# A change to a kernel

A Trainium2 kernel in raw Bass. Each change is traced through the code before it is run; then its result is given, and at the end why.

## The inputs

From the reference program:

~~~python
kernel_name = 'mk_gnn_ffn_d4_gnn_r32_be2b57'
~~~

The reference program's inputs, by name, type and shape:

~~~text
x: float32 [625, 768]
src: int32 [20000]
dst: int32 [20000]
L0_gnn_W1s: float32 [768, 768]
L0_gnn_b1s: float32 [768]
L0_gnn_W1d: float32 [768, 768]
L0_gnn_b1d: float32 [768]
L0_gnn_attn1: float32 [8, 96]
L0_gnn_ln1_w: float32 [768]
L0_gnn_ln1_b: float32 [768]
L0_gnn_Wos: float32 [768, 768]
L0_gnn_bos: float32 [768]
L0_gnn_Wod: float32 [768, 768]
L0_gnn_bod: float32 [768]
L0_gnn_attno: float32 [1, 768]
L0_gnn_lno_w: float32 [768]
L0_gnn_lno_b: float32 [768]
L0_ffn_router_w: float32 [768, 8]
L0_ffn_router_b: float32 [8]
L0_ffn_w1: float32 [8, 768, 3072]
L0_ffn_b1: float32 [8, 3072]
L0_ffn_w2: float32 [8, 3072, 768]
L0_ffn_b2: float32 [8, 768]
L1_gnn_W1: float32 [1024, 768]
L1_gnn_att_src1: float32 [8, 128]
L1_gnn_att_dst1: float32 [8, 128]
L1_gnn_b1: float32 [1024]
L1_gnn_W2: float32 [768, 1024]
L1_gnn_att_src2: float32 [1, 768]
L1_gnn_att_dst2: float32 [1, 768]
L1_gnn_b2: float32 [768]
L1_ffn_w_in: float32 [128, 768]
L1_ffn_g_in: float32 [768]
L1_ffn_w_out: float32 [768, 64]
L1_ffn_g_out: float32 [64]
L2_gnn_W: float32 [768, 768]
L2_gnn_b: float32 [768]
L2_ffn_gate_w: float32 [768, 6]
L2_ffn_gate_b: float32 [6]
L2_ffn_w1: float32 [6, 768, 96]
L2_ffn_b1: float32 [6, 96]
L2_ffn_w2: float32 [6, 96, 768]
L2_ffn_b2: float32 [6, 768]
L3_gnn_W1: float32 [768, 768]
L3_gnn_a_src1: float32 [4, 192]
L3_gnn_a_dst1: float32 [4, 192]
L3_gnn_b1: float32 [768]
L3_gnn_W2: float32 [768, 768]
L3_gnn_a_src2: float32 [4, 192]
L3_gnn_a_dst2: float32 [4, 192]
L3_gnn_b2: float32 [768]
L3_ffn_router_w: float32 [8, 768]
L3_ffn_router_b: float32 [8]
L3_ffn_expert_w: float32 [8, 768, 768]
L3_ffn_expert_b: float32 [8, 768]
~~~

## The kernel

This version passes the check below. Parts that the changes do not touch are left out, as marked.

~~~python
from contextlib import ExitStack
import numpy as np
import concourse.bass as bass
from concourse import mybir
F32 = mybir.dt.float32
BF16 = mybir.dt.bfloat16
F16 = mybir.dt.float16
F32R = mybir.dt.float32r
I32 = mybir.dt.int32
U32 = mybir.dt.uint32
ACT = mybir.ActivationFunctionType
ALU = mybir.AluOpType
AX_X = mybir.AxisListType.X
P = 128
SPLIT = 112
N = 625
R = 125
T = N // R
D = 768
KD = D // P
E = 20000
ET = -(-E // P)
EU = 8
CH = 16
HA = 392
ES = (E + T * (P - 1)) // P
NB = 16
GW = D + 8
FF = 3072
FC = 2
NG = FF // (P * FC)
G1 = KD * FC * P + FC
# ... lines 33 to 39 stand in the diff
G3 = KD // 2 * D
HALF = 313
HALVES = ((0, HALF), (HALF, N))
NEGBIG = -1.0e30
TINY = 1.0e-16
LN_EPS = 1.0e-5
ROUND = 12582912.0
def count_segments():
    out = []
    for c in range(T):
        a, end = c * N, (c + 1) * N
        while a < end:
            b = min(end, (a // 512 + 1) * 512)
            out.append((c, a, b, a % 512 == 0))
            a = b
    return out
HEADS = [
    dict(h=8, c=96, kind="table"),
    dict(h=1, c=768, kind="table"),
    dict(h=8, c=128, kind="gat"),
    dict(h=1, c=768, kind="gat"),
    dict(h=1, c=768, kind="average"),
    dict(h=4, c=192, kind="gat"),
    dict(h=4, c=192, kind="gat"),
# ... lines 64 to 69 left out
TR_CHUNKS = [6, 6, 6, 6, 8, 6, 6, 6, 6, 6, 6]
# ... lines 71 to 82 left out
    if n == 0:
        return lambda s: (s % 8, s // 8)
    return lambda s: (s // T, s % T)
def units_before(n, kinds):
    return sum(T * s["h"] for s in HEADS[:n] if s["kind"] in kinds)
def build(nc, ins, out):
    ctx = ExitStack()
    with ctx:
        def sb(name, shape, dt=F32):
            return ctx.enter_context(nc.sbuf_tensor(name, shape, dt))
        def sem(name):
            return ctx.enter_context(nc.semaphore(name))
        def wait(eng, s, value):
            if isinstance(value, int) and value <= 0:
# ... lines 97 to 106 stand in the diff
        with ExitStack() as early:
            w1s = early.enter_context(nc.sbuf_tensor("w1s", [P, 2, 2, G2], F32R))
            w2s = early.enter_context(nc.sbuf_tensor("w2s", [P, 2, 2, G2], F32R))
            hid2 = early.enter_context(nc.sbuf_tensor("hid2", [P, 2, 2, FC * TU], F32R))
            urowsT2 = early.enter_context(nc.sbuf_tensor("urowsT2", [P, 2, KD * TU], F32R))
        with ExitStack() as early:
            XT2 = early.enter_context(nc.sbuf_tensor("XT2", [P, 2, KD, NP], F32R))
            w3s = early.enter_context(nc.sbuf_tensor("w3s", [P, 4, 2, G3], F32R))
        WB = sb("WB", [P, 2 * 6144])
        O = sb("O", [P, T, 1024])
        F = sb("F", [P, T, 1024])
        PB = sb("PB", [P, 3840])
        X = sb("X", [R, T, D])
        XN = sb("XN", [P, T, D])
        XT = sb("XT", [P, 8, N])
        C = sb("C", [P, T, N])
        NEG = sb("NEG", [P, T, N])
        W = sb("W", [P, 4, N])
        PT = sb("PT", [P, 2, T, R])
        idx = sb("idx", [P, 2 * ES], I32)
# ... lines 127 to 132 stand in the diff
        AT = sb("AT", [8, T, R])
        iota8 = sb("iota8", [P, 8])
        stats = sb("stats", [R, T, 2, 6])
        mv = sb("mv", [R, T, 2])
        var = sb("var", [R, T])
        rstd = sb("rstd", [R, T])
        mhalf = sb("mhalf", [R, T])
        tile_at = sb("tile_at", [P, ES + 1], F16)
        a_s = sb("a_s", [R, T, 8])
        a_d = sb("a_d", [R, T, 8])
        mx = sb("mx", [R, 4])
        nmx = sb("nmx", [R, 4])
        den = sb("den", [R, 4])
        rden = sb("rden", [R, 8])
# ... lines 147 to 149 left out
        dots = sb("dots", [P, EU, 8])
        lgr = sb("lgr", [P, EU, 8])
# ... lines 152 to 165 left out
        before = sb("before", [R, R])
# ... lines 167 to 191 left out
                        for k in range(3)]
        spread = Wz[:, 1200:1200 + T * ET].rearrange("p (b t) -> p b t", b=T)
        tile_of, place_in, src1, dst1 = [F[:, k, GW:GW + ET] for k in range(4)]
        qgap = [F[:, k, GW + 160:GW + 224].bitcast(F16) for k in range(2)]
        ohq = [(O if b < 15 else F)[:, b % 15 // 3 if b < 15 else 4, GW + 64 * (b % 3):GW + 64 * (b % 3) + 64].bitcast(F16)
               for b in range(NB)]
        ohv = [(Wz[:, 1024 + ES * b:1024 + ES * (b + 1)] if b < 9 else PTz[:, ES * (b - 9):ES * (b - 8)]).bitcast(F16)
               for b in range(NB)]
        oht = [O[:, k, GW:GW + 63].bitcast(BF16) for k in range(4)]
        ohs = [Wz[:, 320 * k:320 * k + (N + 1) // 2].bitcast(BF16) for k in range(4)]
        tails = [F[:, k, GW + 232:GW + 240] for k in range(4)]
        gs = [WB[:, u * GW:(u + 1) * GW] for u in range(EU)]
        attx = WB[:, EU * GW:(EU + 1) * GW]
        ohT = [WB[0:R, (EU + 1) * GW + P * b:(EU + 1) * GW + P * (b + 1)] for b in range(2)]
# ... lines 206 to 213 stand in the diff
        uw3 = [C[:, :, :].rearrange("p t n -> p (t n)")[:, 0:G3], NEG[:, :, :].rearrange("p t n -> p (t n)")[:, 0:G3]]
        hidT = WB[0:64, 3072:3072 + N].rearrange("p (t n) -> p t n", t=T)
        uout = Fz[:, 0:SU * D].rearrange("p (s d) -> p s d", s=SU)
        urows = Fz[:, SU * D:2 * SU * D].rearrange("p (s d) -> p s d", s=SU)
        hid = Fz[:, 2 * SU * D:2 * SU * D + 2 * FC * TU].rearrange("p (u n) -> p u n", u=2)
        uw1 = [XN[:, :, :].rearrange("p t d -> p (t d)")[:, G1 * u:G1 * (u + 1)] for u in range(2)]
        uw2 = [PB[:, G2 * u:G2 * (u + 1)] for u in range(2)]
        yT = XTz[:, 0:KD * TU].rearrange("p (k n) -> p k n", k=KD)
        picked = [PB[:, 0:T * D].rearrange("p (t d) -> p t d", t=T), O[:, :, 0:D]]
        def mask(of=None):
            return (of or NEG)[0:R, :, :].rearrange("p t n -> p (t n)")
        def par(slot, width, w=None):
            return PB[0:R, slot * width:slot * width + (w or width)]
        PS = ctx.enter_context(nc.psum_tensor("PS", [P, 8, 512], F32))
# ... lines 228 to 241 left out
        s_pm = sem("edges_moved")
        s_sorted = sem("sorted_edges_ready")
        s_idt = sem("targets_turned")
        s_idc = sem("targets_copied")
        s_seed = sem("sum_banks_opened")
        s_idw = sem("turned_targets_stored")
        s_idb = [sem(f"target_spread{b}_loaded") for b in range(2)]
        s_rem = sem("rest_of_counts_added")
        s_ca = sem("first_columns_copied")
        s_za = sem("first_columns_added")
        s_wa = sem("first_columns_weighed")
        s_tt = sem("turned_onehots_ready")
        s_zp = sem("target_rows_added")
# ... lines 255 to 261 stand in the diff
        s_cnt = sem("counts_ready")
        s_link = sem("vector_link")
        s_mh = sem("minus_half_ready")
        s_var = sem("variances_ready")
        s_rstd = sem("rstds_ready")
        s_mom = sem("row_variances_ready")
        s_root = sem("row_rstds_ready")
        s_rows = sem("rows_ready")
        s_trp = sem("transposed_in_psum")
        s_trc = sem("transposed_copied")
        s_par = sem("params_loaded")
        s_pfree = sem("params_used")
        s_wl = [sem(f"linear_weights{u}") for u in range(2)]
        s_linp = sem("linear_in_psum")
        s_line = sem("linear_evacuated")
        s_frow = sem("table_rows_ready")
        s_tab = sem("tables_written")
        s_gat = [sem(f"rows_gathered{u}") for u in range(EU)]
        s_gc = sem("source_rows_copied")
        s_ng = sem("node_gaps_ready")
        s_ohs = sem("source_onehots_ready")
        s_mul = sem("edge_products_ready")
# ... lines 284 to 290 stand in the diff
        s_ast = sem("terms_copied")
        s_bc = sem("source_terms_broadcast")
        s_many = sem("counts_above_zero_ready")
        s_ln = sem("logarithms_ready")
        s_v = sem("edge_terms_ready")
        s_lm = sem("masked_logits_ready")
        s_e = sem("exps_ready")
        s_p = sem("weights_ready")
        s_tp = sem("weights_transposed")
        s_pt = sem("weights_copied")
        s_op = sem("sums_in_psum")
        s_out = sem("sums_evacuated")
        s_neg = sem("negative_parts_ready")
        s_elu = sem("elu_exps_ready")
# ... lines 305 to 386 left out
        def _(sp):
            def in_two(out, rows, sem):
                for a, b in ((0, SPLIT), (SPLIT, R)):
                    sp.dma_start(out(a, b), rows(a, b)).then_inc(sem, 16)
            def params(g):
                wait(sp, s_pfree, g)
                width, names = PARAMS[g]
                for k, name in enumerate(names):
                    n = ins[name].shape[1]
                    sp.dma_start(PB[:, k * width:k * width + n], ins[name].to_broadcast([P, n]))\
                      .then_inc(s_par, 16)
            def fill_tables():
                sp.wait_ge(s_zero, 1)
                zeros = NEG[:, :, :].rearrange("p t n -> p (t n)")
                flat8 = logits8[0:N * N].rearrange("n h -> (n h)").rearrange("(a p c) -> a p c", a=8, p=R)
                for a, b in ((0, SPLIT), (SPLIT, R)):
# ... lines 403 to 412 stand in the diff
                for c in range(chunks):
                    q = g * chunks + c
                    if c >= 2:
                        sp.wait_ge(s_tt, ES * g + CH * (c - 1))
                    a, b = CH * c, min(CH * (c + 1), ES)
                    sp.dma_start(spread_ids[q % 2][:, 0:(b - a) * P],
                                 targets[a:b].rearrange("(o t) p -> o (t p)", o=1).to_broadcast([P, (b - a) * P]))\
                      .then_inc(s_idb[q % 2], 16)
            def linear_weights(n):
                k, width, _ = LINEARS[n]
                sp.dma_start(wlin[n % 2][:, 0:k * width], ins[LIN_W[n]]).then_inc(s_wl[n % 2], 16)
            def router(n):
                if n:
                    sp.wait_ge(s_mixp, T * n)
# ... lines 427 to 430 left out
            sp.dma_start(idx[:, 0:2 * ET], ins["edges"].rearrange("p t k -> p (t k)")).then_inc(s_idx, 16)
            sp.dma_start(iota, ins["iota"]).then_inc(s_idx, 16)
            sp.dma_start(ident[:], ins["ident"]).then_inc(s_idx, 16)
            in_two(lambda a, b: X[a:b], lambda a, b: ins["x"].rearrange("(t p) d -> p t d", p=R)[a:b], s_x)
# ... lines 435 to 438 left out
            for g in range(2):
# ... lines 440 to 442 left out
                else:
                    sp.wait_ge(s_out, units_before(g, ("table",)))
                    linear_weights(2)
                    linear_weights(3)
                for t in range(T):
                    sp.wait_ge(s_frow, T * 2 * g + t + 1)
                    in_two(lambda a, b: src_rows[t * R + a:t * R + b, :], lambda a, b: F[a:b, t, 0:GW], s_tab)
                if g == 0:
                    sp.wait_ge(s_idc, 1)
                    sp.dma_start(targets[0:P], idT[:, 0, :]).then_inc(s_idw, 16)
                    sp.dma_start(targets[P:ES], idT[0:ES - P, 1, :]).then_inc(s_idw, 16)
                    sp.wait_ge(s_idw, 32)
                spread_targets(g)
                if g == 0:
                    for k in range(2):
                        sp.wait_ge(s_sc[k], 16 * ((ES + 1 - k) // 2))
                    for t in range(T):
                        if t >= 2:
                            sp.wait_ge(s_lm, 8 * (t - 1))
# ... lines 462 to 471 stand in the diff
                first_load(g, expert)
            def first_load(g, expert):
                sp.dma_start(uw1[g % 2], ins["L0_ffn_w1"][bass.ds(expert * NG + g, 1)]
                             .rearrange("o p n -> p (o n)")).then_inc(s_w1[g % 2], 16)
            def second_weights(u, g, expert):
                wait(sp, s_lo2, u * NG + g - 1)
                sp.dma_start(uw2[g % 2], ins["L0_ffn_w2"][bass.ds(expert * NG + g, 1)]
                             .rearrange("o p n -> p (o n)")).then_inc(s_w2[g % 2], 16)
            def unit_loads(u):
                sp.wait_ge(s_ut, u * (KD // 2) + KD // 2)
                sp.dma_start(urows, slot_rows.rearrange("(u s p) d -> u p s d", s=SU, p=P)[bass.ds(u + 1, 1)]
                             .rearrange("o p s d -> p (o s) d")).then_inc(s_ux, 16)
                this = sp.value_load(uexp[0:1, bass.ds(u, 1)], min_val=0, max_val=7)
                then = sp.value_load(uexp[0:1, bass.ds(u + 1, 1)], min_val=0, max_val=7)
# ... lines 486 to 494 left out
            sp.wait_ge(s_plan, 2)
            units = sp.value_load(nunits[0:1, 0:1], min_val=1, max_val=NU)
            expert = sp.value_load(uexp[0:1, 0:1], min_val=0, max_val=7)
            sp.wait_ge(s_scr, 16 * 2 * T)
            sp.dma_start(urows, slot_rows[0:TU].rearrange("(s p) d -> p s d", s=SU)).then_inc(s_ux, 16)
            first_load(0, expert)
            second_weights(0, 0, expert)
            first_load(1, expert)
            unit_loads(0)
            def units_from(u):
                with sp.If(units > u):
                    unit_loads(u)
                    if u + 1 < NU:
# ... lines 508 to 514 stand in the diff
            params(2)
            params(3)
            sp.wait_ge(s_sec, 3)
            params(4)
            sp.dma_start(WB[:, 0:768], ins["L1_ffn_w_in"]).then_inc(s_bw, 16)
            sp.dma_start(WB[0:64, 768:1536], ins["L1_ffn_w_out"]).then_inc(s_bw, 16)
            sp.wait_ge(s_sec, 4)
            params(5)
            linear_weights(6)
            sp.wait_ge(s_sec, 5)
            router(1)
            sp.dma_start(WB[:, 0:3456], ins["L2_ffn_w1"]).then_inc(s_m2w, 16)
            sp.dma_start(WB[0:96, 3456:3456 + 4608], ins["L2_ffn_w2"]).then_inc(s_m2w, 16)
            sp.dma_start(WB[0:96, 8064:8070], ins["L2_ffn_b1"]).then_inc(s_m2w, 16)
# ... lines 529 to 544 left out
            in_two(lambda a, b: rows[a:b], lambda a, b: X[a:b], s_store)
            sp.wait_ge(s_store, 32)
        @block.gpsimd
        def _(pool):
            norms = [n for n in range(ROOTS) if n not in NOT_NORMS]
            def root(n, t):
                pool.wait_ge(s_mom, root_count(n, t))
                pool.tensor_tensor(rstd[:, t:t + 1], var[:, t:t + 1], mhalf[:, t:t + 1], ALU.pow).then_inc(s_root, 1)
            def rsqrt(n):
                if n in norms:
                    for t in range(T):
                        root(n, t)
                else:
                    pool.wait_ge(s_var, NOT_NORMS.index(n) + 1)
                    pool.tensor_tensor(degr[:] if n == 9 else rstd[:], degv[:] if n == 9 else var[:], mhalf[:], ALU.pow)\
                        .then_inc(s_rstd, 1)
            LAG = 6
            def gathers(i):
                u = i % EU
                pool.indirect_dma_start(
                    out=gs[u], out_offset=None, in_=src_rows,
                    in_offset=bass.IndirectOffsetOnAxis(ap=source[:, i:i + 1], axis=0)).then_inc(s_gat[u], 16)
            def scatter(i, g):
                pool.wait_ge(s_lg, ES * g + i + 1)
                if g == 0:
                    wait(pool, s_sc[i % 2], 16 * (i // 2))
# ... lines 571 to 577 stand in the diff
            def edges(g):
                pool.wait_ge(s_tab, 32 * T * (g + 1))
                pool.wait_ge(s_line, 4 * T * (g + 1))
                if g == 0:
                    pool.wait_ge(s_sorted, 1)
                for i in range(ES + LAG):
                    if i < ES:
                        gathers(i)
                    if g == 0 and i == LAG:
                        pool.wait_ge(s_zeroed, LOGITS0)
                    if i >= LAG:
                        scatter(i - LAG, g)
            pool.memset(NEG[:], 0.0).then_inc(s_zero, 1)
# ... lines 591 to 605 stand in the diff
                root(3, t)
            pool.wait_ge(s_zslots, SLOTS0)
            pool.wait_ge(s_slots, 1)
            for k in range(2):
                for t in range(T):
                    pool.indirect_dma_start(
                        out=slot_rows, out_offset=bass.IndirectOffsetOnAxis(ap=slots[:, k, t:t + 1], axis=0),
                        in_=XN[0:R, t, :], in_offset=None).then_inc(s_scr, 16)
            pool.wait_ge(s_plan, 2)
            units = pool.value_load(nunits[0:1, 0:1], min_val=1, max_val=NU)
            def unit_store(u):
                pool.wait_ge(s_uy, u * SU + SU)
                pool.dma_start(slot_outs.rearrange("(u s p) d -> u p s d", s=SU, p=P)[bass.ds(u, 1)]
                               .rearrange("o p s d -> p (o s) d"), uout).then_inc(s_us, 16)
# ... lines 620 to 628 left out
            for t in range(T):
                for k in range(2):
                    pool.indirect_dma_start(
                        out=picked[k][0:R, t, :], out_offset=None, in_=slot_outs,
                        in_offset=bass.IndirectOffsetOnAxis(ap=slots[:, k, t:t + 1], axis=0)).then_inc(s_gat[t], 16)
            for n in range(4, ROOTS):
                rsqrt(n)
        @block.tensor
        def _(pe):
# ... lines 638 to 648 left out
            def turn_targets():
                pe.wait_ge(s_sorted, 1)
                pe.transpose(PS[:, 1, 0:P], idf[:, 1, 0:P], ident[:])
                pe.transpose(PS[0:ES - P, 1, P:2 * P], idf[:, 1, P:ES], ident[:]).then_inc(s_idt, 1)
            def block(i):
                return pe.value_load(chunk[0:1, i:i + 1], min_val=0, max_val=T - 1)
            def first_edges():
                pe.wait_ge(s_line, 2 * T * 2)
                pe.wait_ge(s_zero, 1)
                for bank in (2, 3, 4, 5, 6, 7, 0, 1):
                    if bank == 1:
                        pe.wait_ge(s_idc, 1)
                    mm = pe.matmul(PS[:, bank, :], NEG[:, 0, 0:P], iota[:, 0:512], start=True, stop=False,
# ... lines 662 to 702 left out
            def transpose_rows(n, src):
                per = TR_CHUNKS[n] // 2
                for t in range(T):
                    pe.wait_ge(s_rows, T * n + t + 1)
                    for half in range(2):
                        g = 2 * T * n + 2 * t + half
                        wait(pe, s_trc, g - 3)
                        for k in range(per):
                            kk = half * per + k
                            tr = pe.transpose(PS[:, g % 4, k * R:(k + 1) * R],
                                              src[0:R, t, kk * P:(kk + 1) * P], ident[0:R, 0:R])
                        tr.then_inc(s_trp, 1)
            def linear(n, between=None):
# ... lines 716 to 718 left out
                pe.wait_ge(s_wl[n % 2], 16 * (n // 2 + 1))
# ... lines 720 to 730 left out
            def attend(n):
                h, c, kind = HEADS[n]["h"], HEADS[n]["c"], HEADS[n]["kind"]
                soft = units_before(n, ("table", "gat"))
                gat = units_before(n, ("gat",))
                every = units_before(n, ("table", "gat", "average"))
                gats = sum(s["kind"] == "gat" for s in HEADS[:n])
                heads = sum(s["h"] for s in HEADS[:n] if s["kind"] == "gat")
# ... lines 738 to 745 left out
                def turn(s):
                    t = place(s)[1]
                    if kind == "average":
                        src = C[0:R, t, :]
                    else:
                        pe.wait_ge(s_e, soft + s + 1)
                        src = W[0:R, s % 4, :]
                    wait(pe, s_pt, every + s - 1)
                    for b in range(T):
                        tr = pe.transpose(PSz[0:R, 1024 * (1 + s % 2) + b * P:1024 * (1 + s % 2) + b * P + R],
                                          src[:, b * R:(b + 1) * R], ident[0:R, 0:R])
# ... lines 757 to 771 left out
                if kind == "gat":
# ... lines 773 to 778 left out
                for s in range(units):
                    if kind == "gat" and place(s)[1] == T - 1 and place(s)[0] + 1 < h:
# ... lines 781 to 808 left out
            def expert_out(done, t, u, lhs, rhs, last_u=None):
                wait(pe, s_md, done - 1)
# ... lines 811 to 912 left out
            def mixture1():
                w1 = WB[:, 0:3456].rearrange("p (e k f) -> p e k f", e=6, k=KD)
                w2 = WB[0:96, 3456:3456 + 4608].rearrange("p (e d) -> p e d", e=6)
                hT = Oz[0:96, 0:2 * N].rearrange("p (u n) -> p u n", u=2)
                pe.wait_ge(s_m2w, 48)
                for e in range(6):
                    for hf, (a, b) in enumerate(HALVES):
# ... lines 920 to 929 left out
            def mixture2():
                def two_experts(j):
                    for u in range(2):
                        pe.wait_ge(s_l3, j * 4 + 2 * u + 2)
                        for t in range(T):
                            d = u * T + t
                            wait(pe, s_md, MB3 + d + j * (2 * T) - 1)
                            for half in range(2):
                                for k in range(KD):
                                    for n, (a, b) in enumerate(((0, 0), (0, 1), (1, 0))):
# ... lines 940 to 949 left out
            def bit_layer():
                w1 = WB[:, 0:768].rearrange("p (k o) -> p k o", k=KD)
# ... lines 952 to 966 left out
                for t in range(T):
                    wait(pe, s_badd, t - 1)
                    for half in range(2):
                        mm = pe.matmul(PS[0:R, 4 * (t % 2) + 2 + half, 0:384], hidT[:, t, :],
                                       WB[0:64, 768 + half * 384:768 + (half + 1) * 384], start=True, stop=True)
# ... lines 972 to 1021 left out
        def _(act):
            def transpose_rows(n):
                per = TR_CHUNKS[n] // 2
                for t in range(T):
                    for half in range(2):
                        g = 2 * T * n + 2 * t + half
                        act.wait_ge(s_trp, g + 1)
                        act.copy(XT[:, half * per:(half + 1) * per, t * R:(t + 1) * R],
                                 PS[:, g % 4, 0:per * R].rearrange("p (k n) -> p k n", k=per)).then_inc(s_trc, 1)
# ... lines 1031 to 1048 left out
            def source_gap(i):
                act.activation(sgap, iota16, ACT.Abs, bias=idf[:, 0, i:i + 1], scale=-1.0).then_inc(s_ng, 1)
# ... lines 1051 to 1054 left out
            def first_edges():
# ... lines 1056 to 1061 left out
                for i in range(ES):
                    u = i % EU
                    act.wait_ge(s_gat[u], 16 * (i // EU + 1))
# ... lines 1065 to 1075 left out
            def second_edges():
                act.wait_ge(s_seed, 2)
                for i in range(ES):
                    u = i % EU
                    act.wait_ge(s_gat[u], 16 * ((ES - u + EU - 1) // EU + i // EU + 1))
# ... lines 1081 to 1085 left out
            def attend(n):
                h, kind = HEADS[n]["h"], HEADS[n]["kind"]
                soft = units_before(n, ("table", "gat"))
                every = units_before(n, ("table", "gat", "average"))
                gats = sum(s["kind"] == "gat" for s in HEADS[:n])
                heads = sum(s["h"] for s in HEADS[:n] if s["kind"] == "gat")
                units = T * h
                place = unit_place(n)
                if kind == "gat":
# ... lines 1095 to 1097 left out
                for s in range(units + 2):
                    if kind == "gat" and s < units:
# ... lines 1100 to 1104 left out
                    if kind != "average" and 1 <= s <= units:
# ... lines 1106 to 1195 left out
            def mixture1():
                hT = Oz[0:96, 0:2 * N].rearrange("p (u n) -> p u n", u=2)
                act.wait_ge(s_m2w, 48)
                for e in range(6):
                    wait(act, s_mb, T * (e - 1))
                    for hf, (a, b) in enumerate(HALVES):
                        q = 2 * e + hf
                        act.wait_ge(s_ma, q + 1)
                        act.activation(hT[:, e % 2, a:b], PS[0:96, q % 4, 0:b - a], ACT.Gelu,
                                       bias=WB[0:96, 8064 + e:8065 + e]).then_inc(s_mg, 1)
# ... lines 1206 to 1223 left out
            def bit_layer():
                act.wait_ge(s_bw, 32)
                act.wait_ge(s_bclr, 1)
                act.activation(WB[:, 1536:2304], WB[:, 0:768], ACT.Abs, accum_out=ws[:, 0:1])
                act.activation(WB[0:64, 2304:3072], WB[0:64, 768:1536], ACT.Abs, accum_out=ws[0:64, 1:2])\
# ... lines 1229 to 1276 left out
        def _(dve):
            linked = [0]
            def link(ins):
                linked[0] += 1
                ins.then_inc(s_link, 1)
                dve.wait_ge(s_link, linked[0])
# ... lines 1283 to 1287 left out
            def moments(t, src):
                for half in range(2):
                    ins = dve.bn_stats(stats[:, t, half, :], src[0:R, t, half * 384:(half + 1) * 384])
# ... lines 1291 to 1293 left out
            def layer_norm(n, src, dst, tr=None, w=None, b=None, width=D, measured=False):
                ahead = 2
                for t in range(0 if measured else ahead):
                    moments(t, src)
                for t in range(T):
                    if not measured and t + ahead < T:
                        moments(t + ahead, src)
                    dve.wait_ge(s_root, root_count(n, t))
                    if w is None:
                        ins = dve.tensor_scalar(rows(t, dst), rows(t, src), mv[:, t, 0:1], rstd[:, t:t + 1],
                                                ALU.subtract, ALU.mult)
                    else:
                        link(dve.scalar_tensor_tensor(out=rows(t, dst), in0=rows(t, src), scalar=mv[:, t, 0:1],
                                                      in1=w, op0=ALU.subtract, op1=ALU.mult))
                        ins = dve.scalar_tensor_tensor(out=rows(t, dst), in0=rows(t, dst), scalar=rstd[:, t:t + 1],
                                                       in1=b, op0=ALU.mult, op1=ALU.add)
                    if tr is not None:
                        ins.then_inc(s_rows, 1)
                if tr is None:
                    link(ins)
            def rank_edges():
                dve.tensor_copy(idf[:, 0, 0:ET], given[:, :, 0])
                link(dve.tensor_copy(idf[:, 1, 0:ET], given[:, :, 1]))
                for a in range(E - (ET - 1) * P, P, 32):
                    ins = dve.memset(idf[a:a + 32, :, ET - 1:ET], -1.0)
                dve.tensor_tensor_reduce(out=earlier, in0=ident[:], in1=iota[:, 0:P], scale=1.0, scalar=0.0,
                                         op0=ALU.mult, op1=ALU.add, accum_out=node[:])
                dve.memset(iota16[:, N:N + 1], -2.0)
                dve.tensor_copy(tile_at[:].rearrange("p (k b) -> p b k", b=2),
# ... lines 1323 to 1328 stand in the diff
                dve.tensor_tensor(inb[:, T - 2], ge[:, T - 2], inb[:, T - 1], ALU.subtract)
                link(dve.tensor_tensor(inb[:, 0:T - 2], ge[:, 0:T - 2], ge[:, 1:T - 1], ALU.subtract))
                old, new, shift = inb, run, 1
                while shift < ET:
                    dve.tensor_copy(new[:, :, 0:shift], old[:, :, 0:shift])
                    link(dve.tensor_tensor(new[:, :, shift:ET], old[:, :, shift:ET], old[:, :, 0:ET - shift], ALU.add))
                    old, new, shift = new, ge if new is run else run, 2 * shift
                dve.tensor_copy(tally[:, 0, 0:T], old[:, :, ET - 1]).then_inc(s_rowt, 1)
                units, end, start, base = [tally[:, k, 0:T] for k in range(1, 5)]
                dve.wait_ge(s_roff, 1)
                link(dve.tensor_scalar(units, PS[:, 7, 8:8 + T], 63.5, 1.0 / P, ALU.add, ALU.mult))
                link(dve.tensor_scalar(units, units, ROUND, None, ALU.add))
                link(dve.tensor_scalar(units, units, ROUND, None, ALU.subtract))
                link(dve.tensor_copy(end[:, 0:1], units[:, 0:1]))
# ... lines 1343 to 1345 left out
                link(dve.scalar_tensor_tensor(out=base, in0=start, scalar=float(P), in1=PS[:, 7, 0:T],
# ... lines 1347 to 1356 left out
                dve.tensor_scalar(src1, idf[:, 0, 0:ET], 1.0, None, ALU.add)
                dve.tensor_scalar(dst1, idf[:, 1, 0:ET], 1.0, None, ALU.add)
                link(dve.scalar_tensor_tensor(out=place_in, in0=tile_of, scalar=-float(P), in1=place_in,
# ... lines 1360 to 1364 left out
                link(dve.tensor_scalar(chunkf, tile_at[:, 0:ES], end[:, 0:1], None, ALU.is_ge))
                for b in range(1, T - 1):
                    link(dve.scalar_tensor_tensor(out=chunkf, in0=tile_at[:, 0:ES], scalar=end[:, b:b + 1], in1=chunkf,
                                                  op0=ALU.is_ge, op1=ALU.add))
                link(dve.tensor_copy(chunk, chunkf))
            def edge_values(a, b):
                for t in range(a, min(b, ET)):
                    wait(dve, s_pm, t - NB + 1)
                    dve.tensor_scalar(ohv[t % NB][:, 0:ES], tile_at[:, 0:ES], tile_of[:, t:t + 1], dst1[:, t:t + 1],
                                      ALU.is_equal, ALU.mult)
                    dve.tensor_scalar(ohv[t % NB][:, ES:2 * ES], tile_at[:, 0:ES], tile_of[:, t:t + 1],
                                      src1[:, t:t + 1], ALU.is_equal, ALU.mult).then_inc(s_val, 1)
            def sorted_edges():
                keyf, pad, inside = [F[:, k, GW:GW + ES] for k in range(3)]
# ... lines 1379 to 1385 stand in the diff
                dve.tensor_copy(source, inside)
                link(dve.tensor_tensor(keyf, keyf, pad, ALU.add))
                dve.tensor_copy(key[:], keyf)
                dve.scalar_tensor_tensor(out=idf[:, 1, :], in0=chunkf, scalar=-float(R), in1=idf[:, 1, :],
                                         op0=ALU.mult, op1=ALU.add).then_inc(s_sorted, 1)
                dve.wait_ge(s_sorted, 1)
            def count_onehots(i):
                wait(dve, s_ohu, i - 3)
                ins = dve.tensor_scalar(oht[i % 4][:, 0:R], iota16[:, 0:R], idf[:, 1, i:i + 1], None, ALU.is_equal)
                if i % 2 == 0:
                    ins = dve.tensor_scalar(ohs[i % 4], iota16, idf[:, 0, i:i + 1], None, ALU.is_equal)
                ins.then_inc(s_oh, 1)
# ... lines 1398 to 1403 stand in the diff
            def mask_start():
                dve.tensor_scalar(mask(), mask(C), 1.0, None, ALU.max).then_inc(s_many, 1)
            def mask_end(n):
                off = (Oz if n else XTz)[0:R, 0:T * N]
                link(dve.tensor_scalar(off, mask(C), 0.5, NEGBIG, ALU.is_lt, ALU.mult))
                dve.wait_ge(s_ln, n + 1)
                link(dve.tensor_tensor(mask(), mask(), off, ALU.add))
            def edge_rows(n, g, side, between=None):
                buf = (F, O)[side]
                for t in range(T):
                    for half in range(2):
                        q = 2 * T * n + 2 * t + half
                        dve.wait_ge(s_linp, q + 1)
                        dve.tensor_tensor(buf[0:R, t, half * 384:(half + 1) * 384], PS[0:R, 4 + q % 4, 0:384],
# ... lines 1418 to 1429 left out
            def turned_onehot(g, i):
# ... lines 1431 to 1435 left out
                dve.tensor_scalar(ohT[i % 2], spread_ids[q % 2][0:R, i % CH * P:(i % CH + 1) * P], node[0:R], None,
                                  ALU.is_equal).then_inc(s_tt, 1)
            def first_edges():
                def weigh_first(i):
                    dve.wait_ge(s_za, i + 1)
                    u = i % EU
                    dve.scalar_tensor_tensor(out=gs[u][:, 0:HA], in0=zA, scalar=0.0, in1=attx[:, 0:HA],
                                             op0=ALU.max, op1=ALU.mult).then_inc(s_wa, 1)
                def weigh_last(i):
                    dve.wait_ge(s_zp, i + 1)
                    u = i % EU
# ... lines 1447 to 1449 left out
                def head_sums(i):
                    u = i % EU
# ... lines 1452 to 1454 left out
                def finish(i):
                    u = i % EU
# ... lines 1457 to 1463 left out
                    count_onehots(i)
                    turned_onehot(0, i)
                for i in range(ES):
                    weigh_first(i)
                    if i:
                        head_sums(i - 1)
                    if i + 2 < ES:
                        count_onehots(i + 2)
                    weigh_last(i)
                    if i + 2 < ES:
                        turned_onehot(0, i + 2)
                    if i:
                        finish(i - 1)
                head_sums(ES - 1)
# ... lines 1478 to 1484 stand in the diff
                    return ap.rearrange("p (a c) -> p a c", a=2)
                def weigh(i):
                    u = i % EU
                    dve.wait_ge(s_zp, ES + i + 1)
                    dve.scalar_tensor_tensor(out=halves(gs[u]), in0=zw[i % 4], scalar=0.0, in1=halves(attx),
                                             op0=ALU.max, op1=ALU.mult, accum_out=dots[:, u, 0:1]).then_inc(s_hd, 1)
                def finish(i):
                    u = i % EU
                    dve.wait_ge(s_hd, ES + i + 1)
                    wait(dve, s_alt[u % 2], 16 * (i // 2 - 3))
                    dve.scalar_tensor_tensor(out=lgr[:, u, 0:1], in0=dots[:, u, 0:1], scalar=0.8,
                                             in1=zw[i % 4][:, 1, D - GW // 2:D - GW // 2 + 1],
                                             op0=ALU.mult, op1=ALU.add).then_inc(s_lg, 1)
                dve.memset(attx[:, D:GW], 0.0)
# ... lines 1499 to 1508 left out
            def attend(n, onto_x=False, settled=None):
                h, c, kind = HEADS[n]["h"], HEADS[n]["c"], HEADS[n]["kind"]
                soft = units_before(n, ("table", "gat"))
                gat = units_before(n, ("gat",))
                every = units_before(n, ("table", "gat", "average"))
                units = T * h
                place = unit_place(n)
                def front(s):
                    head, t = place(s)
                    r = s % 4
                    w = W[0:R, r, :]
                    if kind == "gat":
                        dve.wait_ge(s_v, gat + s + 1)
                        link(dve.scalar_tensor_tensor(out=w, in0=w, scalar=0.2, in1=w, op0=ALU.mult, op1=ALU.max))
                        src = w
                    else:
                        wait(dve, s_tp, every + s - 3)
                        if n == 0:
# ... lines 1527 to 1535 stand in the diff
                def back(s):
                    r = s % 4
                    dve.wait_ge(s_e, soft + s + 1)
                    link(dve.tensor_scalar(rden[:, s % 8:s % 8 + 1], den[:, r:r + 1], TINY, None, ALU.add))
                    dve.reciprocal(rden[:, s % 8:s % 8 + 1], rden[:, s % 8:s % 8 + 1]).then_inc(s_p, 1)
                def evacuate(s):
                    head, t = place(s)
                    dve.wait_ge(s_op, every + s + 1)
                    if kind == "average":
                        scale = dinv[:, t:t + 1]
                    else:
                        dve.wait_ge(s_p, soft + s + 1)
                        scale = rden[:, s % 8:s % 8 + 1]
                    to = X if onto_x else O
# ... lines 1550 to 1561 left out
                for s in range(units + 3):
                    if kind != "average" and s < units:
                        front(s)
                    if kind != "average" and 1 <= s <= units:
# ... lines 1566 to 1623 left out
            def attention_terms(n, width, h):
                for t in range(T):
# ... lines 1626 to 1632 left out
                    for side, (tmp, a) in enumerate(((TMP, a_s), (TMP2, a_d))):
# ... lines 1634 to 1700 left out
            def add_expert(done, t, parity, e, measure=False):
                dve.wait_ge(s_mb, done + 1)
                wait(dve, s_md, done)
# ... lines 1704 to 1707 left out
                if measure:
                    dve.wait_ge(s_md, done + 1)
# ... lines 1710 to 1716 left out
            def make_plan():
# ... lines 1718 to 1729 left out
                for t in range(T):
                    ins = dve.scalar_tensor_tensor(out=place_of[:, t, :], in0=start[0:R], scalar=float(TU),
# ... lines 1732 to 1761 left out
            def mixture0():
# ... lines 1763 to 1835 left out
                for t in range(T):
                    dve.wait_ge(s_gat[t], 32 * ((ES - t + EU - 1) // EU) + 32)
# ... lines 1838 to 1874 left out
            def bit_layer():
# ... lines 1876 to 1890 left out
                for w, k in ((WB[:, 0:768], 4), (WB[0:64, 768:1536], 5)):
# ... lines 1892 to 2000 left out
            for t in range(T):
                ins = dve.tensor_tensor(C[0:R, t, t * R:(t + 1) * R], C[0:R, t, t * R:(t + 1) * R],
                                        ident[0:R, 0:R], ALU.add)
            link(ins)
            dve.tensor_reduce(degv[:], C[0:R], AX_X, ALU.add).then_inc(s_var, 1)
# ... lines 2006 to 2041 left out
def _layout(inputs):
# ... lines 2043 to 2047 left out
    ends = np.stack([a["src"], a["dst"]], -1)
    ends = np.concatenate([ends, ends[:ET * P - E]])
    out["edges"] = np.ascontiguousarray(ends.reshape(ET, P, 2).transpose(1, 0, 2))
# ... lines 2051 to 2083 left out
    for n, v in a.items():
        if n not in out and n not in ("src", "dst", "L0_ffn_b1"):
            out[n] = v.reshape(1, -1)
    return out
def kernel(**inputs):
# ... lines 2089 to 2092 left out
    for name, v in _layout(inputs).items():
        arrays["in_" + name] = v
        aps[name] = nc.dram_tensor("in_" + name, v.shape, mybir.dt.from_np(v.dtype), kind="ExternalInput").ap()
    out = nc.dram_tensor("out_0", (N, D), F32, kind="ExternalOutput").ap()
# ... lines 2097 to 2099 left out
~~~

## The check

Each version is built for the chip and then run in the instruction-level simulator with its race detector on. The run must end, and the outputs must be finite and agree with the reference within bounds. A version can fail by a data race, a semaphore race, a deadlock, NaN or inf, wrong values, a read of memory that it has not written, or a refusal by the build. The simulator fills memory that was never written with NaN and refuses most reads of bytes that still belong to an earlier tile.

## Change 1, to the kernel above

~~~diff
--- before.py
+++ after.py
@@ -33,7 +33,7 @@
 G2 = FC * D
 TU = 256
 NU = 8 + (2 * N - 8) // TU
-LOGITS0 = 16 * 2 * 10
+LOGITS0 = 16 * 2 * 9
 SLOTS0 = 16 * (2 * NU + 1)
 SU = TU // P
 NP = (T - 1) * R + P
@@ -97,10 +97,8 @@
                 return
             eng.wait_ge(s, value)
         src_rows = nc.dram_tensor("src_rows", [N, GW], F32, kind="Internal").ap()
-        logits8 = nc.dram_tensor("logits8", [N * N + 1, 8], F32, kind="Internal").ap()
-        logits1 = nc.dram_tensor("logits1", [N * N + 1, 1], F32, kind="Internal").ap()
-        other1 = nc.dram_tensor("other1", [N * N + 1, 1], F32, kind="Internal").ap()
-        tables1 = [logits1, other1]
+        logits8 = nc.dram_tensor("logits8", [N * N + P, 8], F32, kind="Internal").ap()
+        logits1 = nc.dram_tensor("logits1", [N * N + P, 1], F32, kind="Internal").ap()
         targets = nc.dram_tensor("targets", [ES, P], F16, kind="Internal").ap()
         slot_rows = nc.dram_tensor("slot_rows", [(NU + 1) * TU, D], F32, kind="Internal").ap()
         slot_outs = nc.dram_tensor("slot_outs", [NU * TU, D], F32, kind="Internal").ap()
@@ -127,6 +125,7 @@
         key = sb("key", [P, ES], I32)
         idf = sb("idf", [P, 2, ES])
         node = sb("node", [P, 1])
+        no_edge = sb("no_edge", [P, 1])
         idT = sb("idT", [P, 2, P], F16)
         tally = sb("tally", [P, 6, 8])
         ident = sb("ident", [P, P])
@@ -206,8 +205,8 @@
         spread_ids = [WB[:, (EU + 1) * GW + 2 * P + 1024 * b:(EU + 1) * GW + 2 * P + 1024 * (b + 1)].bitcast(F16)
                       for b in range(2)]
         ltile = WB[0:R, 0:10000].rearrange("p (u n h) -> p u n h", u=2, h=8)
-        ltile1 = WB[0:R, 0:2 * T * N].rearrange("p (k t n) -> p k t n", k=2, t=T)
-        blank = WB[:, 10752:12288]
+        ltile1 = WB[0:R, 0:T * N].rearrange("p (t n) -> p t n", t=T)
+        blank = NEG[:, :, :].rearrange("p t n -> p (t n)")[:, 0:D * 2]
         wlin = [WB[:, 6144 * u:6144 * (u + 1)] for u in range(2)]
         TMP = W[:, :, :].rearrange("p a b -> p (a b)")[0:R, 0:1024]
         TMP2 = W[:, :, :].rearrange("p a b -> p (a b)")[0:R, 1024:2048]
@@ -255,7 +254,6 @@
         s_zero = sem("zeros_ready")
         s_low = sem("low_values_ready")
         s_zeroed = sem("logit_tables_zeroed")
-        s_blank = sem("blank_rows_ready")
         s_zslots = sem("slot_tables_zeroed")
         s_oh = sem("onehots_ready")
         s_ohu = sem("onehots_used")
@@ -284,7 +282,7 @@
         s_hd = sem("edge_head_sums_ready")
         s_lg = sem("edge_logits_ready")
         s_sc = [sem(f"edge_logits_scattered{k}") for k in range(2)]
-        s_alt = [sem(f"edge_logits_in_table{k}") for k in range(2)]
+        s_alt = [sem(f"second_edge_logits_scattered{k}") for k in range(2)]
         s_lt = [sem(f"logit_tile_loaded{u}") for u in range(2)]
         s_att = sem("attention_terms_ready")
         s_astp = sem("terms_transposed")
@@ -403,10 +401,9 @@
                     for k in range(8):
                         sp.dma_start(flat8[k, a:b], zeros[a:b]).then_inc(s_zeroed, 16)
                 sp.wait_ge(s_low, 1)
-                for table in tables1:
-                    flat1 = table[0:N * N].rearrange("(p b) h -> p (b h)", p=R)
-                    for a, b in ((0, SPLIT), (SPLIT, R)):
-                        sp.dma_start(flat1[a:b], C[a:b].rearrange("p t n -> p (t n)")).then_inc(s_zeroed, 16)
+                flat1 = logits1[0:N * N].rearrange("(p b) h -> p (b h)", p=R)
+                for a, b in ((0, SPLIT), (SPLIT, R)):
+                    sp.dma_start(flat1[a:b], C[a:b].rearrange("p t n -> p (t n)")).then_inc(s_zeroed, 16)
             def spread_targets(g):
                 chunks = -(-ES // CH)
                 sp.wait_ge(s_frow, 2 * T * (g + 1))
@@ -462,10 +459,10 @@
                         tile = logits8[0:N * N].rearrange("(t p n) h -> t p n h", t=T, p=R)[t]
                         in_two(lambda a, b: ltile[a:b, t % 2], lambda a, b: tile[a:b], s_lt[t % 2])
                 else:
-                    for k, table in enumerate(tables1):
+                    for k in range(2):
                         sp.wait_ge(s_alt[k], 16 * ((ES + 1 - k) // 2))
-                        tiles = table[0:N * N].rearrange("(t p n) h -> p t (n h)", t=T, p=R)
-                        in_two(lambda a, b: ltile1[a:b, k], lambda a, b: tiles[a:b], s_lt[1])
+                    tiles = logits1[0:N * N].rearrange("(t p n) h -> p t (n h)", t=T, p=R)
+                    in_two(lambda a, b: ltile1[a:b], lambda a, b: tiles[a:b], s_lt[1])
             router(0)
             def first_weights(u, g, expert):
                 sp.wait_ge(s_lo1, u * NG + g - 1)
@@ -508,7 +505,7 @@
                         units_from(u + 1)
             units_from(1)
             sp.wait_ge(s_left, 1)
-            sp.wait_ge(s_gat[2], 32 * ((ES - 2 + EU - 1) // EU) + 32)
+            sp.wait_ge(s_gat[T - 1], 32 * ((ES - T + 1 + EU - 1) // EU) + 32)
             linear_weights(4)
             linear_weights(5)
             sp.wait_ge(s_sec, 2)
@@ -571,7 +568,7 @@
                     table, done = logits8, s_sc[i % 2]
                 else:
                     wait(pool, s_alt[i % 2], 16 * (i // 2))
-                    table, done = tables1[i % 2], s_alt[i % 2]
+                    table, done = logits1, s_alt[i % 2]
                 pool.indirect_dma_start(
                     out=table, out_offset=bass.IndirectOffsetOnAxis(ap=key[:, i:i + 1], axis=0),
                     in_=lgr[:, i % EU, 0:HEADS[g]["h"]], in_offset=None).then_inc(done, 16)
@@ -591,15 +588,13 @@
             pool.memset(C[:], NEGBIG).then_inc(s_low, 1)
             pool.wait_ge(s_mh, 1)
             rsqrt(0)
-            edges(0)
-            pool.wait_ge(s_blank, 1)
+            pool.wait_ge(s_wl[1], 16)
             blanks = [(table.rearrange("(a p b) d -> a p (b d)", a=units, p=P), a)
                       for table, units in ((slot_rows, NU + 1), (slot_outs, NU)) for a in range(units)]
-            per = -(-len(blanks) // T)
-            for t in range(T):
-                root(1, t)
-                for flat, a in blanks[per * t:per * (t + 1)]:
-                    pool.dma_start(flat[a], blank).then_inc(s_zslots, 16)
+            for flat, a in blanks:
+                pool.dma_start(flat[a], blank).then_inc(s_zslots, 16)
+            edges(0)
+            rsqrt(1)
             edges(1)
             for t in range(T):
                 root(2, t)
@@ -1323,6 +1318,7 @@
                                 iota[:, 0:ES + 1].rearrange("p (b k) -> p b k", b=2))
                 link(dve.tensor_copy(iota16[:, 0:N], iota))
                 dve.tensor_scalar(earlier, iota[:, 0:P], node[:], None, ALU.is_gt)
+                dve.tensor_scalar(no_edge[:], node[:], float(N * N + N + 1), None, ALU.add)
                 for b in range(T - 1):
                     dve.tensor_scalar(ge[:, b], idf[:, 1, 0:ET], float(R * b), None, ALU.is_ge)
                 link(dve.tensor_scalar(inb[:, T - 1], idf[:, 1, 0:ET], float(R * (T - 1)), None, ALU.is_ge))
@@ -1379,7 +1375,7 @@
                 dve.wait_ge(s_pm, ET)
                 dve.tensor_scalar(idf[:, 0, :], PS[:, 0, ES:2 * ES], 1.0, None, ALU.subtract)
                 link(dve.tensor_scalar(idf[:, 1, :], PS[:, 0, 0:ES], 1.0, None, ALU.subtract))
-                dve.tensor_scalar(pad, idf[:, 1, :], 0.0, float(N * N + N + 1), ALU.is_lt, ALU.mult)
+                dve.tensor_scalar(pad, idf[:, 1, :], 0.0, no_edge[:], ALU.is_lt, ALU.mult)
                 dve.tensor_scalar(inside, idf[:, 0, :], 0.0, None, ALU.max)
                 link(dve.scalar_tensor_tensor(out=keyf, in0=idf[:, 1, :], scalar=float(N), in1=idf[:, 0, :],
                                               op0=ALU.mult, op1=ALU.add))
@@ -1398,6 +1394,7 @@
             def counts_out():
                 dve.wait_ge(s_ohu, ES)
                 dve.wait_ge(s_zeroed, LOGITS0)
+                dve.wait_ge(s_zslots, SLOTS0)
                 dve.tensor_copy(C[0:R, :, 0:512], PS[0:R, 0:T, :])
                 dve.tensor_copy(C[0:R, :, 512:N], rest).then_inc(s_cnt, 1)
                 dve.wait_ge(s_cnt, 1)
@@ -1478,7 +1475,6 @@
                 finish(ES - 1)
                 counts_out()
                 mask_start()
-                dve.memset(blank, 0.0).then_inc(s_blank, 1)
                 mask_end(0)
             def second_edges():
                 def halves(ap):
@@ -1527,9 +1523,8 @@
                             dve.wait_ge(s_lt[t % 2], 32 * (t // 2 + 1))
                             src = ltile[:, t % 2, :, head]
                         else:
-                            dve.wait_ge(s_lt[1], 32 * 4)
-                            link(dve.tensor_tensor(w, ltile1[:, 0, t, :], ltile1[:, 1, t, :], ALU.max))
-                            src = w
+                            dve.wait_ge(s_lt[1], 32 * 3)
+                            src = ltile1[:, t, :]
                     link(dve.tensor_tensor_reduce(out=w, in0=src, in1=NEG[0:R, t, :], scale=1.0, scalar=NEGBIG / 10,
                                                   op0=ALU.add, op1=ALU.max, accum_out=mx[:, r:r + 1]))
                     dve.tensor_scalar(nmx[:, r:r + 1], mx[:, r:r + 1], -1.0, None, ALU.mult).then_inc(s_lm, 1)
~~~

### Trace

1. The hunks in diff order.
 - `LOGITS0` goes from 320 to 288.
 - `logits8` and `logits1` get N*N+P rows; `other1` and `tables1` go.
 - A new `no_edge` [P,1] appears.
 - `ltile1` becomes [R,T,N]; `blank` moves from `WB[:,10752:12288]` to the first 1536 columns of `NEG`.
 - `s_blank` is removed and `s_alt` renamed.
 - `fill_tables` fills one `logits1`. SP loads one set of tiles after both `s_alt`. SP's late wait moves from `s_gat[2]` to `s_gat[T-1]`.
 - The second scatter targets `logits1` for every i.
 - Pool stores the blanks before `edges(0)`, behind `s_wl[1]` >= 16, and `rsqrt(1)` replaces the interleaved roots.
 - DVE writes `no_edge`, uses it in `pad`, waits for `s_zslots` in `counts_out`, drops the blank memset, and `front` reads `ltile1[:, t, :]` after 32*3.

2. Count for `s_zeroed`. `flat8` takes 2 halves times 8 = 16 DMAs, `flat1` takes 2, so 18*16 = 288 = `LOGITS0`. The waits by Pool before scatter 0 and by DVE in `counts_out` both mean every fill has landed, including those reading `C`, before DVE overwrites `C`.

3. Keys of padding. Both ids come out as -1, so `keyf` = -625-1 = -626. `pad` adds 390625+625+1+p, giving 390625+p. With p up to 127 the top key is 390752, and the table has 390753 rows: in bounds. All values stay under 2^24, so fp32 is exact. For a real edge `is_lt` gives 0 and the key is dst*625+src. The fill and the tile loads use only `[0:N * N]`, so padding rows are never read back.

4. `no_edge` itself. Is `node` ready? `node` is the `accum_out` of the ident*iota reduction, several instructions earlier. `link(dve.tensor_copy(iota16[:, 0:N], iota))` stands between and waits, and `earlier` already reads `node` at this point. The product is read in `sorted_edges`, after dozens of links. An fp32 pointer beside the immediate 0.0 in one `tensor_scalar` is legal: the Trainium skill's page on DVE scalar operands says an immediate is fp32 whatever the other scalar's dtype. The tensor adds 4 bytes per partition before padding; the total cannot be formed from the printed lines.

5. One table, two scatters in flight. Scatter i waits for `s_alt[i % 2]` at 16*(i//2). For i=0 and 1 nothing is waited for; i=2 waits for scatter 0; i=81 needs 640 on `s_alt[1]`, which is scatters 1..79; i=160 needs 1280 on `s_alt[0]`. So scatter i-1 may still be in flight. Can both hit the same row? ES = 20635//128 = 161. A repeated edge in adjacent columns, or two wholly padded columns with partition p at row 390625+p, can do so. Repeated real edges carry the same logit, and padding rows are never consumed, so the stored result does not depend on the order. Would the detector object? The g=0 path has exactly this shape: `s_sc[i % 2]` at 16*(i//2), one `logits8`, the same keys, and formerly one padding row for all partitions. The new path makes repeats rarer within one DMA. The hazard is thus no stronger than one the check already accepted, though the printed lines show no wait that orders the pair.

6. `lgr` reuse. `finish(i)` overwrites slot i%8 last read by scatter i-8. It waits for `s_alt[u % 2]` at 16*(i//2-3): i=8 needs 16 (scatter 0), i=160 needs 1232 (77 even scatters, the last being 152). Unchanged and sufficient.

7. Reading back. Even scatters number 81 and odd 80; SP waits for 16*81 and 16*80 before loading `tiles`, so all writes have landed. `s_lt[1]` receives t=1 and t=3 in g=0 (64), then two halves (32): 96 = 32*3. The load shapes are [rows,5,625] on both sides. The former maximum over two tables is replaced by one table seeded with NEGBIG, which has the same values. `src` is [125,625], as `w` is. The `s_tp` wait that guards `w` remains.

8. Blank contents. TU=256 rows over 128 partitions is 2 rows, 2*768 = 1536 columns, equal to `D * 2`. NU = 8+1242//256 = 12, so 13+12 = 25 DMAs and 400 = `SLOTS0`. Who next overwrites `NEG`? `mask_start`, after `counts_out`, which now waits for 400. Before that `NEG` serves as zeros for `flat8` and for the PE matmuls, all reads.

9. Is the `NEG` memset complete before Pool's DMA reads it? Queue order alone does not prove that: the GPSIMD page of the Trainium skill warns that successive Pool instructions are no barrier between cores. Pool passes `s_mh`, the `s_mom` waits of `rsqrt(0)`, and `s_wl[1]` >= 16. SP takes `s_zero` at the head of `fill_tables`; if that precedes `linear_weights(1)`, the weights' semaphore carries the order. The call positions are among the left-out lines, so this cannot be closed by print. In time, the memset starts first, and a second memset of `C`, five roots and a weight load stand between.

10. Deadlock. Does `s_wl[1]` depend on later Pool work? `edges(0)` needs `s_line` >= 20, which itself needs linear 1 and its weights, with `rsqrt(0)` before it on Pool. So the wait asks nothing new. The next increment, `linear_weights(3)`, follows SP's `s_out` wait, which depends on `edges(0)`; it cannot meet the Pool wait early. The DVE wait for `s_zslots` depends on DMAs issued before any gather. The removed `s_blank` wait guarded only the old DVE memset, which is gone too.

11. `rsqrt(1)` issues the same five `root(1, t)`, and nothing between them is needed by DVE. The former `blank` in `WB` now has no reader in the printed lines.

12. SP's late wait. `s_gat[4]` counts (161-4+7)//8 = 20 gathers per pass, 640 for two, plus 32 for `picked`: the expression gives 672, reachable and final. The pool's picked gathers do not depend on SP's later weights in the printed lines.

13. Weighing. Every changed count matches its increments, keys stay in bounds, and lifetimes of `C`, `NEG` and `WB` close. Two data-race risks remain: the overlapping scatters, matched by the accepted `logits8` path, and the Pool memset feeding Pool DMAs, whose riskiest read is `pool.dma_start(flat[a], blank)`. The printed waits before it are `s_mh`, the `s_mom` waits of `rsqrt(0)` and `pool.wait_ge(s_wl[1], 16)`. The forecast is a pass, with a data race as the main alternative.

Verdict before the run: it passes the check (chance of passing: 69 in 100).

### Result

The version passed the check.

## Why change 1 passed

A near version failed with a data race:

~~~text
RaceCondition: Single-core race (core 0)
READ(node) without proper synchronization with prior op WRITE(node) which is DVE instruction #8, but this READ is only synchronized with DVE instructions through #4.
Prior Instruction I-66689 : DVE TENSOR_TENSOR_REDUCE out=[dt.float32@XT_set+4688:[[5000, 128], [1, 128]], dt.float32@node_set:[[1, 128], [1, 1]]] in=[dt.float32@ident_set:[[128, 128], [1, 128]], dt.float32@XT_set+3750:[[5000, 128], [1, 128]], 0, 1] isa_opcode=174 verify=True op_name=TENSOR_TENSOR_REDUCE rd1_en=True subdim=0 shape=CustomDveShape.TTSS imm2=0.0 row=1 perf_max=0 stateful=False 
[cut]
~~~

From that version to this one:

~~~diff
--- before.py
+++ after.py
@@ -1315,9 +1315,9 @@
                                          op0=ALU.mult, op1=ALU.add, accum_out=node[:])
                 dve.memset(iota16[:, N:N + 1], -2.0)
-                dve.tensor_scalar(no_edge[:], node[:], float(N * N + N + 1), None, ALU.add)
                 dve.tensor_copy(tile_at[:].rearrange("p (k b) -> p b k", b=2),
                                 iota[:, 0:ES + 1].rearrange("p (b k) -> p b k", b=2))
                 link(dve.tensor_copy(iota16[:, 0:N], iota))
                 dve.tensor_scalar(earlier, iota[:, 0:P], node[:], None, ALU.is_gt)
+                dve.tensor_scalar(no_edge[:], node[:], float(N * N + N + 1), None, ALU.add)
                 for b in range(T - 1):
                     dve.tensor_scalar(ge[:, b], idf[:, 1, 0:ET], float(R * b), None, ALU.is_ge)
~~~

The easiest place to break was the new read of `node` on the engine that writes it. `dve.tensor_tensor_reduce(... accum_out=node[:])` carries no increment, so the new `dve.tensor_scalar(no_edge[:], node[:], ...)` needs a completed semaphore wait in between. That is supplied by `link(dve.tensor_copy(iota16[:, 0:N], iota))`: it increments `s_link` at the copy's completion and DVE waits for that count. DVE runs as a strict FIFO, so the earlier reduction is covered. The existing read of `node` in `earlier` relies on the same link.

In the near version the `no_edge` line stood above that link, right after the `iota16` memset. The message says so: the write of `node` is DVE instruction #8, while the read was synchronized only through #4. The differing hunk only moves the line below the link.

The deciding rule comes from the message and a skill page: the Trainium skill's VectorE page says the DRAIN does not make a same-engine read-after-write safe. It also reports that one intervening DVE op removed the stale read it measured. The near version had the memset in between, so harm on a chip there is not shown (not run).

The later read of `no_edge[:]` in `pad` follows further links, the last of them on `idf[:, 1, :]`.

The trace in hindsight. The forecast was right. Step 4 decided it: it named the `iota16` link as what stands between the write of `node` and its new read, which is exactly the line whose side the near version got wrong. Recounted and agreeing: 288 for `LOGITS0`, top key 390752 in 390753 rows, 400 for `SLOTS0`, 96 on `s_lt[1]`, 672 on `s_gat[4]`. Step 9 rested on left-out call positions, and steps 9 and 11 assumed that roots 0 and 1 are not in the unprinted `NOT_NORMS`. The pass settles, for the checker only, the doubts about overlapping scatters into `logits1` and about Pool's memset of `NEG` before the blank DMAs. On a chip both were not run.

To carry over. When a change adds a read of a small DVE result such as an `accum_out` value on DVE itself, find the first wait on a semaphore that the writer, or a later DVE instruction, increments at completion, and check that the new read stands below that wait, because queue order alone is not enough.
